# Reordering the second batch's gate and normalisation steps on the Vector and Pool queues

A Trainium2 kernel in raw Bass, reviewed for correctness before it was run.

## The reference

~~~python
import numpy as np
import jax
import jax.numpy as jnp
def _softmax(x, axis=-1):
    return jax.nn.softmax(x, axis=axis)
def _gelu(x):
    return jax.nn.gelu(x, approximate=True)
def _silu(x):
    return jax.nn.silu(x)
def _sigmoid(x):
    return jax.nn.sigmoid(x)
def _layernorm(x, axis=-1, eps=1e-05):
    m = jnp.mean(x, axis=axis, keepdims=True)
    v = jnp.var(x, axis=axis, keepdims=True)
    return (x - m) / jnp.sqrt(v + eps)
def _scatter_add(tgt, idx, src, axis=0):
    return tgt.at[idx].add(src)
def _segment_sum(src, seg, n):
    return jax.ops.segment_sum(src, seg, n)
kernel_name = 'mk_xattn_seq_d1_seqx_r4_473709'
def setup_inputs(seed: int=0):
    np.random.seed(seed)
    _w = jnp.asarray
    def _rec_inputs():
        import jax
        import jax.numpy as jnp
        _rk = jax.random.key(seed)
        x = -0.000125 + 0.9999 * jax.random.normal(jax.random.fold_in(_rk, 1), (2, 512, 512), jnp.float32)
        _lenS = 512 - jax.random.randint(jax.random.fold_in(_rk, 7), (2,), 0, max(1, 512 // 4) + 1, jnp.int32)
        _lenS2 = 1024 - jax.random.randint(jax.random.fold_in(_rk, 8), (2,), 0, max(1, 1024 // 4) + 1, jnp.int32)
        _ctx_1024P = jax.random.normal(jax.random.fold_in(_rk, 11), (2, 16, 256), jnp.float32)
        _ctx_1024c = jax.random.dirichlet(jax.random.fold_in(_rk, 511), 0.3 * jnp.ones((16,), jnp.float32), (2, 1024))
        _ctx_1024t = jnp.einsum('bsk,bkd->bsd', _ctx_1024c, _ctx_1024P)
        _ctx_1024t = _ctx_1024t * jax.lax.rsqrt(jnp.mean(jnp.square(_ctx_1024t)) + 1e-12) * 0.953939
        ctx_1024 = 4.13588e-05 + 0.999923 * (_ctx_1024t + 0.3 * jax.random.normal(jax.random.fold_in(_rk, 611), (2, 1024, 256), jnp.float32))
        return (x, ctx_1024)
    x, ctx_1024 = _rec_inputs()
    def _L0_xattn_setup():
        import jax, jax.numpy as jnp
        import numpy as np
        EPS = 1e-06
        def _rmsnorm(x, w):
            var = jnp.mean(jnp.square(x), axis=-1, keepdims=True)
            return x * jax.lax.rsqrt(var + EPS) * w
        key = jax.random.key(seed)
        ks = jax.random.split(key, 6)
        B, N, M = (4, 1024, 512)
        d_model, memory_dim = (512, 256)
        hidden_states = jax.random.normal(ks[0], (B, N, d_model), dtype=jnp.float32)
        memory = jax.random.normal(ks[1], (B, M, memory_dim), dtype=jnp.float32)
        W_mem = jax.random.normal(ks[2], (d_model, memory_dim), dtype=jnp.float32) / np.sqrt(memory_dim)
        W_gate = jax.random.normal(ks[3], (d_model, 2 * d_model), dtype=jnp.float32) / np.sqrt(2 * d_model)
        b_gate = jax.random.normal(ks[4], (d_model,), dtype=jnp.float32) * 0.01
        norm_w = jnp.ones((d_model,), dtype=jnp.float32)
        return {'hidden_states': hidden_states, 'memory': memory, 'W_mem': W_mem, 'W_gate': W_gate, 'b_gate': b_gate, 'norm_w': norm_w}
    _L0_xattn_all = _L0_xattn_setup()
    _L0_xattn_in = {k: v for k, v in _L0_xattn_all.items() if k in ('W_mem', 'W_gate', 'b_gate', 'norm_w')}
    del _L0_xattn_all
    return {'x': x, 'ctx_1024': ctx_1024, 'L0_xattn_W_mem': _L0_xattn_in['W_mem'], 'L0_xattn_W_gate': _L0_xattn_in['W_gate'], 'L0_xattn_b_gate': _L0_xattn_in['b_gate'], 'L0_xattn_norm_w': _L0_xattn_in['norm_w']}
def reference(x, ctx_1024, L0_xattn_W_mem, L0_xattn_W_gate, L0_xattn_b_gate, L0_xattn_norm_w):
    import jax
    import jax.numpy as jnp
    def _L0_xattn_ref(hidden_states, memory, W_mem, W_gate, b_gate, norm_w):
        import jax, jax.numpy as jnp
        import numpy as np
        EPS = 1e-06
        def _rmsnorm(x, w):
            var = jnp.mean(jnp.square(x), axis=-1, keepdims=True)
            return x * jax.lax.rsqrt(var + EPS) * w
        D = hidden_states.shape[-1]
        memory_proj = jnp.einsum('bme,de->bmd', memory, W_mem)
        scores = jnp.einsum('bnd,bmd->bnm', hidden_states, memory_proj) / jnp.sqrt(jnp.float32(D))
        attn = jax.nn.softmax(scores, axis=-1)
        memory_context = jnp.einsum('bnm,bmd->bnd', attn, memory_proj)
        gate_input = jnp.concatenate([hidden_states, memory_context], axis=-1)
        gate = jax.nn.sigmoid(jnp.einsum('bnf,df->bnd', gate_input, W_gate) + b_gate)
        fused = hidden_states + gate * memory_context
        return _rmsnorm(fused, norm_w)
    x = _L0_xattn_ref(x, ctx_1024, L0_xattn_W_mem, L0_xattn_W_gate, L0_xattn_b_gate, L0_xattn_norm_w)
    return x
_drawn_inputs = setup_inputs
def setup_inputs(seed=0):
    import zlib
    import numpy as np
    out = dict(_drawn_inputs(seed))
    spreads = {'L0_xattn_norm_w': (1.0, 0.2)}
    factors = {'L0_xattn_b_gate': 53.777}
    for name, (base, spread) in spreads.items():
        noise = np.random.default_rng([zlib.crc32(name.encode()), seed]).standard_normal(out[name].shape)
        drawn = base * np.exp(spread * noise) if base else spread * noise
        out[name] = jnp.asarray(drawn.astype(out[name].dtype))
    for name, factor in factors.items():
        out[name] = (out[name] * factor).astype(out[name].dtype)
    return out
~~~

## The kernel before

This version passed the check below.

~~~python
import concourse.bass as bass
from concourse import mybir
from contextlib import ExitStack
def xattn_kernel(nc, xT, ctxT, ctxN, w_mem, w_memT, w_gateT, x_rows, b_gate, norm_w, out):
    f32 = mybir.dt.float32
    f32r = mybir.dt.float32r
    ALU = mybir.AluOpType
    ACT = mybir.ActivationFunctionType
    MAX_OF = bass.bass_isa.ReduceOp.max
    SUM_OF = bass.bass_isa.ReduceOp.add
    Q = 32
    P = 128
    B, _, KD, N = xT.shape
    KE, M = ctxT.shape[2:]
    KM = M // P
    D, E = KD * P, KE * P
    T = N // P
    BANK = 512
    SCALE = float(D) ** -0.5
    EPS = 1e-6
    RING = 7
    WARM = 35
    BANKS = 6
    assert N == BANK and D == BANK and M == 2 * BANK and KE == 2 and T == 4
    ctx = ExitStack()
    with ctx:
        def sb(name, shape, dt=f32):
            return ctx.enter_context(nc.sbuf_tensor(name, shape, dt))
        def pair(name, shape):
            return sb(name + "_hi", shape, f32r), sb(name + "_lo", shape, f32r)
        def sem(name):
            return ctx.enter_context(nc.semaphore(name))
        xT_s = pair("xT", [P, B, KD, N])
        ctxT_s = pair("ctxT", [P, KE, M])
        ctxN_s = pair("ctxN", [P, KM, E])
        wm_s = pair("wm", [P, KE, KD, P])
        wmT_s = pair("wmT", [P, KE, D])
        wgT_s = pair("wgT", [P, 2 * KD, D])
        qT_s = pair("qT", [P, KE, N])
        aT_s = [w[:, KD:KD + KE] for w in wgT_s]
        pT_s = pair("pT", [P, KM, N])
        wcT_s = [w[:].rearrange("p c k n -> p c (k n)") for w in wm_s]
        ring = sb("ring", [P, RING, BANK])
        scores_sb = sb("scores_sb", [P, KM, N])
        top = sb("top", [P, N])
        shift = sb("shift", [P, N])
        warm = sb("warm", [P, P], mybir.dt.bfloat16)
        one = sb("one", [P, 1])
        table = sb("table", [P, 1])
        bias = sb("bias", [P, D])
        gain = sb("gain", [P, D])
        xr = sb("xr", [P, 2, D])
        gx = sb("gx", [P, 2, D])
        gate = sb("gate", [P, 2, D])
        res = sb("res", [P, 2, D])
        inv_sum = sb("inv_sum", [P, B * T])
        half_inv = sb("half_inv", [P, B * T])
        mean_sq = sb("mean_sq", [P, B * T + 1])
        rstd = sb("rstd", [P, B * T])
        neg_half = sb("neg_half", [P, 1])
        wide = ctx.enter_context(nc.psum_tensor("wide", [P, BANKS, BANK], f32))
        acc = ctx.enter_context(nc.psum_tensor("acc", [P, 2, BANK], f32))
        blocks = []
        index_of = {}
        def block(key, src, operand, *place):
            hi, lo = (o[(slice(None), *place)] for o in operand)
            index_of[key] = len(blocks)
            blocks.append((src, hi, lo, key))
        def wm_block(c, half):
            ks = slice(half * KD // 2, (half + 1) * KD // 2)
            block(("wm", c, half), w_mem[:, c, ks], wm_s, c, ks)
        def xT_block(b, k):
            block(("xT", b, k), xT[b, :, k], xT_s, b, k)
        def ctxT_block(b, c, h):
            cols = slice(h * BANK, (h + 1) * BANK)
            block(("ctxT", b, c, h), ctxT[b, :, c, cols], ctxT_s, c, cols)
        def ctxN_block(b, j):
            rows = slice(2 * j, 2 * j + 2)
            block(("ctxN", b, j), ctxN[b, :, rows], ctxN_s, rows)
        def wgT_block(k):
            block(("wgT", k), w_gateT[:, k], wgT_s, k)
        wm_block(0, 0)
        xT_block(0, 0)
        xT_block(0, 1)
        wm_block(1, 0)
        wm_block(0, 1)
        xT_block(0, 2)
        xT_block(0, 3)
        wm_block(1, 1)
        for h in range(2):
            for c in range(KE):
                ctxT_block(0, c, h)
        for k in range(KD):
            xT_block(1, k)
        for k in range(KD, 2 * KD):
            wgT_block(k)
        for j in range(KM // 2):
            ctxN_block(0, j)
        for h in range(2):
            for c in range(KE):
                ctxT_block(1, c, h)
        for k in range(KD):
            wgT_block(k)
        for c in range(KE):
            block(("wmT", c), w_memT[:, c], wmT_s, c)
        for j in range(KM // 2):
            ctxN_block(1, j)
        NB = len(blocks)
        LAST = B * T - 1
        HALVES = (slice(0, D // 2), slice(D // 2, D))
        def slot(i):
            hi = blocks[i][1]
            if len(hi.shape) == 2:
                return ring[:, i % RING, 0:hi.shape[1]]
            a, c = hi.shape[1:]
            return ring[:, i % RING, 0:a * c].rearrange("p (a c) -> p a c", a=a)
        ON_DVE = set(range(0, 12)) | {13, 15, 17} | set(range(20, 28))
        HI_ON_DVE = {20, 21}
        dve_hi = [i for i in range(NB) if i in HI_ON_DVE]
        act_hi = [i for i in range(NB) if i not in HI_ON_DVE]
        dve_lo = [i for i in range(NB) if i in ON_DVE]
        pool_lo = [i for i in range(NB) if i not in ON_DVE]
        loaded = [sem(f"loaded{i}") for i in range(NB)]
        vec_loaded = sem("vec_loaded")
        x_loaded = [sem(f"x_loaded{i}") for i in range(2)]
        stored = [sem(f"stored{i}") for i in range(2)]
        warm_set = sem("warm_set")
        one_set = sem("one_set")
        neg_half_set = sem("neg_half_set")
        act_ready = sem("act_ready")
        hi_act = sem("hi_act")
        hi_dve = sem("hi_dve")
        lo_dve = sem("lo_dve")
        lo_pool = sem("lo_pool")
        q_sum = sem("q_sum")
        scores_sum = sem("scores_sum")
        wc_sum = sem("wc_sum")
        a_sum = sem("a_sum")
        gx_sum = sem("gx_sum")
        ga_sum = sem("ga_sum")
        mc_sum = sem("mc_sum")
        q_hi, q_lo = sem("q_hi"), sem("q_lo")
        copied = sem("copied")
        maxed = sem("maxed")
        shift_set = sem("shift_set")
        shifted = sem("shifted")
        exped = sem("exped")
        pT_hi = sem("pT_hi")
        pT_lo = sem("pT_lo")
        summed = sem("summed")
        total_set = sem("total_set")
        total_turned = sem("total_turned")
        wc_hi, wc_lo = sem("wc_hi"), sem("wc_lo")
        a_hi, a_lo = sem("a_hi"), sem("a_lo")
        inv_done = sem("inv_done")
        half_done = sem("half_done")
        gx_done = sem("gx_done")
        arg_done = sem("arg_done")
        tanh_done = sem("tanh_done")
        gated = sem("gated")
        fused = sem("fused")
        ga_half, mc_half = sem("ga_half"), sem("mc_half")
        gated_half, fused_half = sem("gated_half"), sem("fused_half")
        gained, last_gained = sem("gained"), sem("last_gained")
        mean_done = sem("mean_done")
        rstd_done = sem("rstd_done")
        res_done = sem("res_done")
        last_res = sem("last_res")
        def nth_tile(b, t):
            return T * b + t + 1
        def nth_score(b, k):
            return KM * b + k + 1
        def nth_join(b, k):
            return (KM - 1) * b + k
        def nth_chunk(b, c):
            return KE * b + c + 1
        def gx_before(j):
            return {T: (T, T + 1), T + 1: ()}.get(j, (j,))
        uses = [("scores", 0, k) for k in range(KM)] + [("wc", c) for c in range(KE)]
        uses += [("scores", 1, k) for k in range(KM)]
        for j in range(LAST):
            uses += [("gx", n) for n in gx_before(j)] + [("ga", j), ("mc", j)]
        uses += [("gx", LAST)] + [(use, LAST, h) for use in ("ga", "mc") for h in range(2)]
        def bank(*use):
            return uses.index(use) % BANKS
        def wait_bank(eng, *use):
            n = uses.index(use) - BANKS
            if n < 0:
                return
            kind, i = uses[n][0:2]
            if kind == "scores":
                eng.wait_ge(copied, nth_score(i, uses[n][2]))
            else:
                eng.wait_ge({"wc": wc_lo, "gx": gx_done, "ga": arg_done, "mc": gated}[kind],
                            i + 1)
        def wait_hi(eng, i):
            if i in HI_ON_DVE:
                eng.wait_ge(hi_dve, dve_hi.index(i) + 1)
            else:
                eng.wait_ge(hi_act, act_hi.index(i) + 1)
        def wait_lo(eng, i):
            if i in ON_DVE:
                eng.wait_ge(lo_dve, dve_lo.index(i) + 1)
            else:
                eng.wait_ge(lo_pool, pool_lo.index(i) + 1)
        def wait_place(eng, key):
            if key[0:2] == ("ctxT", 1):
                eng.wait_ge(scores_sum, nth_score(0, KM - 1))
            if key[0:2] == ("ctxN", 1):
                eng.wait_ge(a_sum, nth_chunk(0, KE - 1))
        block_ctx = ctx.enter_context(nc.Block())
        @block_ctx.sync
        def _(sp):
            def load_x(j):
                sp.dma_start(xr[:, j % 2], x_rows[j]).then_inc(x_loaded[j % 2], 16)
            for i, (src, _, _, key) in enumerate(blocks):
                if i >= RING:
                    wait_hi(sp, i - RING)
                    wait_lo(sp, i - RING)
                sp.dma_start(slot(i), src).then_inc(loaded[i], 16)
                if key == ("xT", 1, KD - 1):
                    sp.dma_start(bias[:], b_gate.partition_broadcast(P)).then_inc(vec_loaded, 16)
                    sp.dma_start(gain[:], norm_w.partition_broadcast(P)).then_inc(vec_loaded, 16)
                if key == ("wgT", 0):
                    load_x(0)
                    load_x(1)
            for j in range(LAST):
                sp.wait_ge(res_done, j + 1)
                sp.dma_start(out[j], res[:, j % 2]).then_inc(stored[j % 2], 16)
                if j + 2 < B * T:
                    load_x(j + 2)
            sp.wait_ge(last_res, 1)
            sp.dma_start(out[LAST], res[:, LAST % 2]).then_inc(stored[LAST % 2], 16)
            for done in stored:
                sp.wait_ge(done, 16 * B * T // 2)
        @block_ctx.gpsimd
        def _(pool):
            nc.gpsimd.memset(neg_half[:], -0.5).then_inc(neg_half_set, 1)
            def split_lo(i):
                _, hi, lo, key = blocks[i]
                wait_hi(pool, i)
                wait_place(pool, key)
                nc.gpsimd.tensor_tensor(lo, slot(i), hi.bitcast(f32), ALU.subtract).then_inc(lo_pool, 1)
            def maximum(b):
                pool.wait_ge(maxed, nth_join(b, KM - 1))
                if b:
                    pool.wait_ge(total_turned, b)
                nc.gpsimd.partition_all_reduce(shift[:], top[:], P, MAX_OF).then_inc(shift_set, 1)
                pool.wait_ge(shift_set, b + 1)
            def add_probs(b, k):
                pool.wait_ge(exped, nth_score(b, k))
                if k >= 2:
                    pool.wait_ge(summed, nth_join(b, k - 1))
                nc.gpsimd.tensor_tensor(top[:], scores_sb[:, 0] if k == 1 else top[:], scores_sb[:, k],
                                        ALU.add).then_inc(summed, 1)
            def total(b):
                pool.wait_ge(summed, nth_join(b, KM - 1))
                pool.wait_ge(shifted, nth_score(b, KM - 1))
                nc.gpsimd.partition_all_reduce(shift[:], top[:], P, SUM_OF).then_inc(total_set, 1)
            def gain_rows(j):
                pool.wait_ge(fused, j + 1)
                if j == 0:
                    pool.wait_ge(vec_loaded, 32)
                if j >= 2:
                    pool.wait_ge(stored[j % 2], 16 * (j // 2))
                nc.gpsimd.tensor_tensor(res[:, j % 2], gate[:, j % 2], gain[:], ALU.mult)\
                    .then_inc(gained, 1)
            def norm_factor(j):
                pool.wait_ge(mean_done, j + 1 + (j == LAST))
                col = slice(j, j + 1)
                nc.gpsimd.tensor_tensor(rstd[:, col], mean_sq[:, j + (j == LAST):j + (j == LAST) + 1],
                                        neg_half[:], ALU.pow).then_inc(rstd_done, 1)
            for i in (12, 14, 16, 18, 19):
                split_lo(i)
            maximum(0)
            for k in range(1, KM):
                add_probs(0, k)
            total(0)
            for i in range(28, NB):
                split_lo(i)
            maximum(1)
            pool.wait_ge(neg_half_set, 1)
            add_probs(1, 1)
            for j in range(T):
                gain_rows(j)
                norm_factor(j)
                for k in range(2 * j + 2, min(2 * j + 4, KM)):
                    add_probs(1, k)
            total(1)
            for j in range(T, LAST):
                gain_rows(j)
                norm_factor(j)
            norm_factor(LAST)
        @block_ctx.scalar
        def _(act):
            act.wait_ge(one_set, 1)
            nc.scalar.activation(table[:], one[:], ACT.Exp).then_inc(act_ready, 1)
            def split_hi(*ids):
                for i in ids:
                    _, hi, _, key = blocks[i]
                    act.wait_ge(loaded[i], 16)
                    wait_place(act, key)
                    nc.scalar.activation(hi, slot(i), ACT.Copy).then_inc(hi_act, 1)
            def query_hi(b, c):
                act.wait_ge(q_sum, nth_chunk(b, c))
                if b:
                    act.wait_ge(scores_sum, nth_score(b - 1, KM - 1))
                nc.scalar.activation(qT_s[0][:, c], acc[:, c], ACT.Copy, scale=SCALE).then_inc(q_hi, 1)
            def copy_scores(b, k):
                act.wait_ge(scores_sum, nth_score(b, k))
                if b:
                    act.wait_ge(pT_lo, nth_score(b - 1, k))
                    act.wait_ge(summed, nth_join(b - 1, max(k, 1)))
                nc.scalar.activation(scores_sb[:, k], wide[:, bank("scores", b, k)], ACT.Copy)\
                    .then_inc(copied, 1)
            def probabilities(b, k):
                act.wait_ge(shifted, nth_score(b, k))
                nc.scalar.activation(scores_sb[:, k], scores_sb[:, k], ACT.Exp).then_inc(exped, 1)
                act.wait_ge(exped, nth_score(b, k))
                if b and k == 0:
                    act.wait_ge(a_sum, nth_chunk(b - 1, KE - 1))
                nc.scalar.activation(pT_s[0][:, k], scores_sb[:, k], ACT.Copy).then_inc(pT_hi, 1)
            def weight_hi(c):
                act.wait_ge(wc_sum, c + 1)
                nc.scalar.activation(wcT_s[0][:, c], wide[:, bank("wc", c)], ACT.Copy).then_inc(wc_hi, 1)
            def attended_hi(b, c):
                act.wait_ge(a_sum, nth_chunk(b, c))
                if b:
                    act.wait_ge(mc_sum, nth_tile(b - 1, T - 1))
                nc.scalar.activation(aT_s[0][:, c], acc[:, c], ACT.Copy).then_inc(a_hi, 1)
            def gate_tanh(j):
                act.wait_ge(arg_done, j + 1)
                nc.scalar.activation(gate[:, j % 2], gate[:, j % 2], ACT.Tanh, scale=0.5)\
                    .then_inc(tanh_done, 1)
            def normalize(j):
                act.wait_ge(gained, j + 1)
                act.wait_ge(rstd_done, j + 1)
                nc.scalar.activation(res[:, j % 2], res[:, j % 2], ACT.Copy,
                                     scale=rstd[:, j:j + 1]).then_inc(res_done, 1)
            split_hi(0, 1, 2, 3, 4, 5, 6, 7, 8, 9)
            query_hi(0, 0)
            split_hi(10)
            query_hi(0, 1)
            split_hi(11, 12, 13)
            for k in range(KM):
                copy_scores(0, k)
                if k < 6:
                    split_hi(14 + k)
            split_hi(22, 23)
            query_hi(1, 0)
            split_hi(24, 25, 26)
            query_hi(1, 1)
            split_hi(27, 28)
            probabilities(0, 0)
            probabilities(0, 1)
            split_hi(29)
            probabilities(0, 2)
            weight_hi(0)
            probabilities(0, 3)
            probabilities(0, 4)
            weight_hi(1)
            probabilities(0, 5)
            split_hi(30)
            probabilities(0, 6)
            split_hi(31)
            probabilities(0, 7)
            split_hi(32, 33)
            attended_hi(0, 0)
            attended_hi(0, 1)
            for k in range(KM):
                copy_scores(1, k)
                if k < 4:
                    split_hi(34 + k)
            gate_tanh(0)
            probabilities(1, 0)
            probabilities(1, 1)
            for j in range(1, T - 1):
                probabilities(1, 2 * j)
                gate_tanh(j)
                normalize(j - 1)
                probabilities(1, 2 * j + 1)
            probabilities(1, KM - 2)
            probabilities(1, KM - 1)
            gate_tanh(T - 1)
            normalize(T - 2)
            attended_hi(1, 0)
            attended_hi(1, 1)
            normalize(T - 1)
            for j in range(T, LAST):
                gate_tanh(j)
                if j < LAST - 1:
                    normalize(j)
            for h, cols in enumerate(HALVES):
                act.wait_ge(arg_done, LAST + h + 1)
                nc.scalar.activation(gate[:, LAST % 2, cols], gate[:, LAST % 2, cols], ACT.Tanh, scale=0.5)\
                    .then_inc(tanh_done, 1)
            normalize(LAST - 1)
        @block_ctx.vector
        def _(dve):
            nc.vector.memset(warm[:].bitcast(mybir.dt.uint32), 0).then_inc(warm_set, 1)
            nc.vector.memset(one[:], 1.0).then_inc(one_set, 1)
            def split(*ids):
                for i in ids:
                    _, hi, _, key = blocks[i]
                    dve.wait_ge(loaded[i], 16)
                    wait_place(dve, key)
                    nc.vector.tensor_copy(hi, slot(i)).then_inc(hi_dve, 1)
                split_lo(*ids)
            def split_lo(*ids):
                for i in ids:
                    _, hi, lo, key = blocks[i]
                    wait_hi(dve, i)
                    wait_place(dve, key)
                    nc.vector.tensor_tensor(lo, slot(i), hi.bitcast(f32), ALU.subtract).then_inc(lo_dve, 1)
            def query_lo(b, c):
                dve.wait_ge(q_hi, nth_chunk(b, c))
                nc.vector.scalar_tensor_tensor(out=qT_s[1][:, c], in0=acc[:, c], scalar=SCALE,
                                               in1=qT_s[0][:, c].bitcast(f32), op0=ALU.mult,
                                               op1=ALU.subtract).then_inc(q_lo, 1)
            def running_max(b, k):
                dve.wait_ge(copied, nth_score(b, k))
                if k == 1:
                    if b:
                        dve.wait_ge(inv_done, b * P // Q)
                else:
                    dve.wait_ge(maxed, nth_join(b, k - 1))
                nc.vector.tensor_tensor(top[:], scores_sb[:, k],
                                        scores_sb[:, 0] if k == 1 else top[:], ALU.max).then_inc(maxed, 1)
            def shift_scores(b, k):
                dve.wait_ge(shift_set, b + 1)
                dve.wait_ge(copied, nth_score(b, k))
                nc.vector.tensor_tensor(scores_sb[:, k], scores_sb[:, k], shift[:], ALU.subtract)\
                    .then_inc(shifted, 1)
            def probs_lo(b, k):
                dve.wait_ge(pT_hi, nth_score(b, k))
                nc.vector.tensor_tensor(pT_s[1][:, k], scores_sb[:, k], pT_s[0][:, k].bitcast(f32),
                                        ALU.subtract).then_inc(pT_lo, 1)
            def weight_lo(c):
                dve.wait_ge(wc_hi, c + 1)
                nc.vector.tensor_tensor(wcT_s[1][:, c], wide[:, bank("wc", c)], wcT_s[0][:, c].bitcast(f32),
                                        ALU.subtract).then_inc(wc_lo, 1)
            def attended_lo(b, c):
                dve.wait_ge(a_hi, nth_chunk(b, c))
                nc.vector.tensor_tensor(aT_s[1][:, c], acc[:, c], aT_s[0][:, c].bitcast(f32),
                                        ALU.subtract).then_inc(a_lo, 1)
            def inverses(b):
                cols = slice(T * b, T * b + T)
                dve.wait_ge(total_set, b + 1)
                nc.vector.transpose(top[:], shift[:]).then_inc(total_turned, 1)
                dve.wait_ge(total_turned, b + 1)
                by_tile = top[:].rearrange("p (t n) -> p t n", t=T)
                for q in range(P // Q):
                    rows = slice(q * Q, (q + 1) * Q)
                    nc.vector.reciprocal(inv_sum[rows, cols], by_tile[rows, :, q * Q]).then_inc(inv_done, 1)
                dve.wait_ge(inv_done, (b + 1) * P // Q)
                nc.vector.tensor_scalar(half_inv[:, cols], inv_sum[:, cols], 0.5, None, ALU.mult)\
                    .then_inc(half_done, 1)
            def gate_x(b, t):
                j = T * b + t
                if j == 0:
                    dve.wait_ge(vec_loaded, 32)
                dve.wait_ge(gx_sum, j + 1)
                nc.vector.tensor_tensor(gx[:, j % 2], wide[:, bank("gx", j)], bias[:], ALU.add)\
                    .then_inc(gx_done, 1)
            def gate_arg(b, t):
                j = T * b + t
                dve.wait_ge(gx_done, j + 1)
                dve.wait_ge(ga_sum, j + 1)
                if j >= 2:
                    dve.wait_ge(gained, j - 1)
                    dve.wait_ge(mean_done, j - 1)
                nc.vector.scalar_tensor_tensor(out=gate[:, j % 2], in0=wide[:, bank("ga", j)],
                                               scalar=inv_sum[:, j:j + 1], in1=gx[:, j % 2],
                                               op0=ALU.mult, op1=ALU.add).then_inc(arg_done, 1)
            def gated_context(b, t):
                j = T * b + t
                dve.wait_ge(tanh_done, j + 1)
                dve.wait_ge(mc_sum, j + 1)
                nc.vector.scalar_tensor_tensor(out=gate[:, j % 2], in0=gate[:, j % 2], scalar=1.0,
                                               in1=wide[:, bank("mc", j)], op0=ALU.add,
                                               op1=ALU.mult).then_inc(gated, 1)
            def fuse(b, t):
                j = T * b + t
                dve.wait_ge(gated, j + 1)
                dve.wait_ge(half_done, b + 1)
                dve.wait_ge(x_loaded[j % 2], 16 * (j // 2 + 1))
                nc.vector.scalar_tensor_tensor(out=gate[:, j % 2], in0=gate[:, j % 2],
                                               scalar=half_inv[:, j:j + 1], in1=xr[:, j % 2],
                                               op0=ALU.mult, op1=ALU.add).then_inc(fused, 1)
            def mean_square(j):
                dve.wait_ge(fused, j + 1)
                nc.vector.tensor_tensor_reduce(gx[:, j % 2], gate[:, j % 2], gate[:, j % 2], 1.0 / D, EPS,
                                               ALU.mult, ALU.add, mean_sq[:, j:j + 1]).then_inc(mean_done, 1)
            def finish(b, t):
                gated_context(b, t)
                fuse(b, t)
                mean_square(T * b + t)
            def finish_last():
                n = LAST % 2
                dve.wait_ge(gx_done, LAST + 1)
                dve.wait_ge(gained, LAST - 1)
                for h, cols in enumerate(HALVES):
                    dve.wait_ge(ga_half, h + 1)
                    nc.vector.scalar_tensor_tensor(out=gate[:, n, cols],
                                                   in0=wide[:, bank("ga", LAST, h), cols],
                                                   scalar=inv_sum[:, LAST:], in1=gx[:, n, cols],
                                                   op0=ALU.mult, op1=ALU.add).then_inc(arg_done, 1)
                dve.wait_ge(x_loaded[n], 16 * (LAST // 2 + 1))
                def gated_half_row(h, cols):
                    dve.wait_ge(tanh_done, LAST + h + 1)
                    dve.wait_ge(mc_half, h + 1)
                    nc.vector.scalar_tensor_tensor(out=gate[:, n, cols], in0=gate[:, n, cols],
                                                   scalar=1.0, in1=wide[:, bank("mc", LAST, h), cols],
                                                   op0=ALU.add, op1=ALU.mult).then_inc(gated_half, 1)
                def fused_half_row(h, cols):
                    dve.wait_ge(gated_half, h + 1)
                    nc.vector.scalar_tensor_tensor(out=gate[:, n, cols], in0=gate[:, n, cols],
                                                   scalar=half_inv[:, LAST:], in1=xr[:, n, cols],
                                                   op0=ALU.mult, op1=ALU.add).then_inc(fused_half, 1)
                def mean_half(h, cols, start):
                    dve.wait_ge(fused_half, h + 1)
                    if h:
                        dve.wait_ge(mean_done, LAST + 1)
                    nc.vector.tensor_tensor_reduce(gx[:, n, cols], gate[:, n, cols], gate[:, n, cols],
                                                   1.0 / D, start, ALU.mult, ALU.add,
                                                   mean_sq[:, LAST + h:LAST + h + 1]).then_inc(mean_done, 1)
                gated_half_row(0, HALVES[0])
                fused_half_row(0, HALVES[0])
                gated_half_row(1, HALVES[1])
                mean_half(0, HALVES[0], EPS)
                fused_half_row(1, HALVES[1])
                mean_half(1, HALVES[1], mean_sq[:, LAST:LAST + 1])
                dve.wait_ge(stored[n], 16 * (LAST // 2))
                nc.vector.tensor_tensor(res[:, n], gate[:, n], gain[:], ALU.mult).then_inc(last_gained, 1)
                dve.wait_ge(last_gained, 1)
                dve.wait_ge(rstd_done, LAST + 1)
                nc.vector.tensor_scalar(res[:, n], res[:, n], rstd[:, LAST:], None, ALU.mult)\
                    .then_inc(last_res, 1)
            split_lo(0, 1, 2, 3, 4, 5, 6, 7, 8, 9)
            query_lo(0, 0)
            split_lo(10)
            query_lo(0, 1)
            split_lo(11, 13)
            running_max(0, 1)
            running_max(0, 2)
            split_lo(15)
            running_max(0, 3)
            split_lo(17)
            running_max(0, 4)
            split(20)
            running_max(0, 5)
            split(21)
            running_max(0, 6)
            running_max(0, 7)
            split_lo(22, 23)
            query_lo(1, 0)
            split_lo(24, 25)
            query_lo(1, 1)
            shift_scores(0, 0)
            shift_scores(0, 1)
            shift_scores(0, 2)
            split_lo(26)
            probs_lo(0, 0)
            shift_scores(0, 3)
            probs_lo(0, 1)
            shift_scores(0, 4)
            weight_lo(0)
            probs_lo(0, 2)
            shift_scores(0, 5)
            probs_lo(0, 3)
            shift_scores(0, 6)
            probs_lo(0, 4)
            weight_lo(1)
            shift_scores(0, 7)
            probs_lo(0, 5)
            probs_lo(0, 6)
            probs_lo(0, 7)
            split_lo(27)
            attended_lo(0, 0)
            attended_lo(0, 1)
            inverses(0)
            for k in range(1, KM):
                running_max(1, k)
            gate_x(0, 0)
            gate_arg(0, 0)
            shift_scores(1, 0)
            shift_scores(1, 1)
            finish(0, 0)
            for t in range(1, T - 1):
                probs_lo(1, 2 * t - 2)
                gate_x(0, t)
                shift_scores(1, 2 * t)
                gate_arg(0, t)
                probs_lo(1, 2 * t - 1)
                shift_scores(1, 2 * t + 1)
                finish(0, t)
            probs_lo(1, KM - 4)
            shift_scores(1, KM - 2)
            gate_x(0, T - 1)
            shift_scores(1, KM - 1)
            gate_arg(0, T - 1)
            probs_lo(1, KM - 3)
            probs_lo(1, KM - 2)
            probs_lo(1, KM - 1)
            finish(0, T - 1)
            attended_lo(1, 0)
            attended_lo(1, 1)
            for t in range(T - 1):
                gate_x(1, t)
                if t == 0:
                    inverses(1)
                gate_arg(1, t)
                finish(1, t)
            gate_x(1, T - 1)
            finish_last()
        @block_ctx.tensor
        def _(pe):
            HI, LO = 0, 1
            PASSES = ((HI, HI), (HI, LO), (LO, HI))
            def keep_warm(n):
                for _ in range(n):
                    nc.tensor.matmul(wide[:, BANKS - 1, 0:P], warm[:], warm[:], start=True, stop=True)
            def product(psum, terms, done):
                n = 0
                for left, right in PASSES:
                    for stationary, moving, wait in terms:
                        if (left, right) == (HI, HI) and wait is not None:
                            wait(HI)
                        if (left, right) == (HI, LO) and wait is not None:
                            wait(LO)
                        last = nc.tensor.matmul(psum, stationary(left), moving(right), start=(n == 0),
                                                stop=(n == 3 * len(terms) - 1))
                        n += 1
                last.then_inc(done, 1)
            def input_wait(key):
                def wait(half):
                    if half == HI:
                        wait_hi(pe, index_of[key])
                    else:
                        wait_lo(pe, index_of[key])
                return wait
            def queries(b, c, ks):
                if b and ks[0] == 0:
                    pe.wait_ge(q_lo, nth_chunk(b - 1, c))
                for k in ks:
                    wm_i, xT_i = index_of["wm", c, 2 * k // KD], index_of["xT", b, k]
                    for left, right in ((HI, HI), (LO, HI), (HI, LO)):
                        if (left, right) == (HI, HI):
                            wait_hi(pe, wm_i)
                            wait_hi(pe, xT_i)
                        elif left == LO:
                            wait_lo(pe, wm_i)
                        else:
                            wait_lo(pe, xT_i)
                        last = nc.tensor.matmul(acc[:, c], wm_s[left][:, c, k], xT_s[right][:, b, k],
                                                start=(k == 0 and (left, right) == (HI, HI)),
                                                stop=(k == KD - 1 and (left, right) == (HI, LO)))
                if ks[-1] == KD - 1:
                    last.then_inc(q_sum, 1)
            def scores(b, *ks):
                for c in range(KE):
                    for k in ks:
                        if c == 0:
                            wait_bank(pe, "scores", b, k)
                        i = index_of["ctxT", b, c, k * P // BANK]
                        first = k * P % BANK == 0
                        for left, right in ((HI, HI), (LO, HI), (HI, LO)):
                            if (left, right) == (HI, HI) and first:
                                wait_hi(pe, i)
                                pe.wait_ge(q_hi, nth_chunk(b, c))
                            if left == LO and first:
                                wait_lo(pe, i)
                            if right == LO and first:
                                pe.wait_ge(q_lo, nth_chunk(b, c))
                            last = nc.tensor.matmul(wide[:, bank("scores", b, k)],
                                                    ctxT_s[left][:, c, k * P:(k + 1) * P],
                                                    qT_s[right][:, c],
                                                    start=(c == 0 and (left, right) == (HI, HI)),
                                                    stop=(c == KE - 1 and right == LO))
                        if c == KE - 1:
                            last.then_inc(scores_sum, 1)
            def gate_weights(c):
                wait_bank(pe, "wc", c)
                product(wide[:, bank("wc", c)],
                        [(lambda s, k=k: wm_s[s][:, c, k], lambda s, k=k: wgT_s[s][:, KD + k],
                          input_wait(("wgT", KD + k))) for k in range(KD)], wc_sum)
            def attended(b):
                if b == 0:
                    pe.wait_ge(q_lo, nth_chunk(1, KE - 1))
                else:
                    pe.wait_ge(a_lo, nth_chunk(b - 1, KE - 1))
                for k in range(KM):
                    ctx_i = index_of["ctxN", b, k // 2]
                    for left, right in ((HI, HI), (LO, HI), (HI, LO)):
                        if (left, right) == (HI, HI):
                            wait_hi(pe, ctx_i)
                            pe.wait_ge(pT_hi, nth_score(b, k))
                        elif left == LO:
                            wait_lo(pe, ctx_i)
                        else:
                            pe.wait_ge(pT_lo, nth_score(b, k))
                        for c in range(KE):
                            last = nc.tensor.matmul(acc[:, c], ctxN_s[left][:, k, c * P:(c + 1) * P],
                                                    pT_s[right][:, k],
                                                    start=(k == 0 and (left, right) == (HI, HI)),
                                                    stop=(k == KM - 1 and right == LO))
                            if k == KM - 1 and right == LO:
                                last.then_inc(a_sum, 1)
            def gate_from_x(b, t):
                j = T * b + t
                wait_bank(pe, "gx", j)
                rows = slice(t * P, (t + 1) * P)
                product(wide[:, bank("gx", j)],
                        [(lambda s, k=k: xT_s[s][:, b, k, rows], lambda s, k=k: wgT_s[s][:, k],
                          input_wait(("wgT", k)) if j == 0 else None) for k in range(KD)], gx_sum)
            def from_attended(b, t):
                j = T * b + t
                rows = slice(t * P, (t + 1) * P)
                if t == 0:
                    pe.wait_ge(a_lo, nth_chunk(b, KE - 1))
                if j == 0:
                    pe.wait_ge(wc_lo, KE)
                whole = slice(0, D)
                for use, weights, done, done_half in (("ga", wcT_s, ga_sum, ga_half),
                                                      ("mc", wmT_s, mc_sum, mc_half)):
                    for h, cols in enumerate(HALVES if j == LAST else (whole,)):
                        key = (use, j, h) if j == LAST else (use, j)
                        wait_bank(pe, *key)
                        product(wide[:, bank(*key), cols],
                                [(lambda s, c=c: aT_s[s][:, c, rows], lambda s, c=c: weights[s][:, c, cols],
                                  input_wait(("wmT", c)) if j == 0 and use == "mc" else None)
                                 for c in range(KE)], done_half if j == LAST else done)
            pe.wait_ge(warm_set, 1)
            keep_warm(WARM)
            halves = (range(0, KD // 2), range(KD // 2, KD))
            for ks in halves:
                for c in range(KE):
                    queries(0, c, ks)
            scores(0, 0, 1, 2)
            for k in range(3, KM):
                scores(0, k)
            queries(1, 0, range(KD))
            queries(1, 1, range(KD))
            gate_weights(0)
            gate_weights(1)
            attended(0)
            for k in range(KM):
                scores(1, k)
            for j in range(B * T):
                if j == T:
                    attended(1)
                for n in gx_before(j):
                    gate_from_x(n // T, n % T)
                from_attended(j // T, j % T)
def kernel(x, ctx_1024, L0_xattn_W_mem, L0_xattn_W_gate, L0_xattn_b_gate, L0_xattn_norm_w):
    import numpy as np
    import concourse.bacc as bacc
    from concourse.bass_utils import run_bass_kernel_spmd
    P = 128
    x, mem, wm, wg = (np.asarray(a) for a in (x, ctx_1024, L0_xattn_W_mem, L0_xattn_W_gate))
    B, N, D = x.shape
    M, E = mem.shape[1:]
    KD, KE, KM = D // P, E // P, M // P
    arrays = {
        "xT": x.reshape(B, N, KD, P).transpose(0, 3, 2, 1),
        "ctxT": mem.reshape(B, M, KE, P).transpose(0, 3, 2, 1),
        "ctxN": mem.reshape(B, KM, P, E).transpose(0, 2, 1, 3),
        "w_mem": wm.reshape(KD, P, KE, P).transpose(1, 2, 0, 3),
        "w_memT": wm.reshape(D, KE, P).transpose(2, 1, 0),
        "w_gateT": wg.reshape(D, 2 * KD, P).transpose(2, 1, 0),
        "x_rows": x.reshape(B * N // P, P, D),
        "b_gate": np.asarray(L0_xattn_b_gate),
        "norm_w": np.asarray(L0_xattn_norm_w),
    }
    arrays = {name: np.ascontiguousarray(a) for name, a in arrays.items()}
    nc = bacc.Bacc("TRN2", target_bir_lowering=False, num_devices=1)
    args = [nc.dram_tensor(name, a.shape, mybir.dt.from_np(a.dtype), kind="ExternalInput").ap()
            for name, a in arrays.items()]
    out = nc.dram_tensor("out", (B * N // P, P, D), mybir.dt.float32, kind="ExternalOutput").ap()
    xattn_kernel(nc, *args, out)
    r = run_bass_kernel_spmd(nc, [arrays], core_ids=[0])
    return r.results[0]["out"].reshape(B, N, D)
~~~

## The change

The second batch's tail should start sooner and leave fewer gaps on the Vector engine. Pool runs `total(1)` as soon as the last probabilities are added, ahead of row tile 3's gain and norm work. Vector takes `inverses(1)` before any batch-1 gate work. After tile 4, each tile's `gate_x` is issued one tile ahead, between `gate_arg` and `finish` of the tile before, so it fills the time in which Scalar computes the tanh.

~~~diff
--- before.py
+++ after.py
@@ -280,15 +280,15 @@
                 split_lo(i)
             maximum(1)
             pool.wait_ge(neg_half_set, 1)
             add_probs(1, 1)
-            for j in range(T):
+            for j in range(T - 1):
                 gain_rows(j)
                 norm_factor(j)
-                for k in range(2 * j + 2, min(2 * j + 4, KM)):
+                for k in (2 * j + 2, 2 * j + 3):
                     add_probs(1, k)
             total(1)
-            for j in range(T, LAST):
+            for j in range(T - 1, LAST):
                 gain_rows(j)
                 norm_factor(j)
             norm_factor(LAST)
         @block_ctx.scalar
@@ -604,15 +604,14 @@
             probs_lo(1, KM - 1)
             finish(0, T - 1)
             attended_lo(1, 0)
             attended_lo(1, 1)
+            inverses(1)
+            gate_x(1, 0)
             for t in range(T - 1):
-                gate_x(1, t)
-                if t == 0:
-                    inverses(1)
                 gate_arg(1, t)
+                gate_x(1, t + 1)
                 finish(1, t)
-            gate_x(1, T - 1)
             finish_last()
         @block_ctx.tensor
         def _(pe):
             HI, LO = 0, 1
~~~

## The check

The check is the build for the chip, then a run in the instruction-level simulator with its race detector on. The run must end, and the outputs must be finite and agree with the reference within bounds. The ways it can end:

A. it passes
B. a data race: two accesses to the same memory (SBUF, PSUM or DRAM) that nothing orders, a PSUM bank conflict among them
C. a semaphore race: a wait that different increments can meet, or an increment or clear that is not ordered with a wait and can change what the wait sees
D. deadlock or hang: instructions wait on each other for ever, whether the build finds the cycle, the simulator stops, or the run times out
E. NaN or inf turns up in an output or on the way
F. wrong values: finite, but they differ from the reference by more than the check allows
G. a read of memory that was never written or still holds another tile's data, or an access out of bounds
H. the build refuses the kernel: no space, an operand or instruction that the hardware rules do not allow, or a check of the builder such as low-precision accumulation
I. the chip stops the program with an error

## The review, before the run

**Pool order.** The old loop added k = 2,3 / 4,5 / 6,7 / none. The new loop adds the same six in three trips, then runs `total(1)`, then `gain_rows(3)`. `summed` still reaches 14 before `total(1)`. `gained` and `rstd_done` still rise in tile order.

**Deadlock.** `inverses(1)` needs `total_set` 2. That needs `summed` 14, `shifted` 16 and `gain_rows(0..2)`.
- `gain_rows(2)` needs the store of tile 0, hence `normalize(0)`, which Scalar runs before `probabilities(1, 3)`.
- Scalar's `normalize(3)` waits for `gained` 4, now behind `total(1)`. What `total(1)` needs from Scalar, the probabilities included, Scalar has already issued.
- No cycle found.

**PSUM banks.** From `uses`, gx4=30, gx5=31, mc4=33, gx6=36 and gx7=39.
- gx6 reuses gx4's bank and waits for `gx_done` 5. gx7 reuses mc4's bank and waits for `gated` 5. ga6 reuses gx5's bank and waits for `gx_done` 6.
- Each is met by Vector work issued before the `gate_x` or `gate_arg` that needs the product. `gx_done`, `arg_done` and `gated` still count in tile order.

**`top`, `shift`, `inv_sum`.** The transpose waits for `total_set`, after Pool's last use of `top`. The half-inverse waits for `inv_done` 8, so `gate_arg(1, 0)` reads finished values. Safe.

**`gate`, `res`, `xr`.** `gate_arg(j)` waits for `gained` and `mean_done` at j-1. `finish_last` waits for `gx_done` 8, and `gate_x` of tile 7 follows `mean_square(5)`. Later stores and loads keep their waits. Safe.

**`gx`: least trust.** It has two slots, `j % 2`, and, before `finish_last`, two writers on Vector. `gate_x` writes the sum. `mean_square(j)` writes its elementwise product to the same `gx[:, j % 2]` as scratch. The new order is:

gate_x 4, gate_arg 4, gate_x 5, finish 4, gate_arg 5, gate_x 6, finish 5, gate_arg 6, gate_x 7, finish 6.

`mean_square(4)`, the end of finish 4, writes `gx[:, 0]`. `gate_x` for tile 6 writes `gx[:, 0]` again with only `gate_arg(5)` between. The waits in that stretch are:
- `gx_done` 6: signalled by gate_x 5, which now precedes `mean_square(4)`.
- `ga_sum` 6: PE, whose bank waits reach only earlier Vector steps.
- `gained` 4: tile 3.
- `mean_done` 4: `mean_square(0..3)`, one short of tile 4.
- `gx_sum` 7: PE, whose chain reaches only `gx_done` 5, `arg_done` 4 and `gated` 4.

None shows `mean_square(4)` finished. It would take `mean_done` 5 before tile 6's write. Tile 7 against `mean_square(5)` on slot 1 is the same: `gate_arg(6)` asks for `mean_done` 5, while 6 is needed.

Previously gate_x 5 followed `mean_square(4)`, so the `gx_done` wait in `gate_arg(5)` covered it, as did the own-engine waits inside finish 5. The move removes both.

Tile 5 against `mean_square(3)` is safe: `inverses(1)` and the `gx_done` 5 wait stand between.

**Does a same-engine write pair count?** In-order Vector execution would very probably give right values, so wrong numbers are unlikely. The kernel nevertheless carries waits for same-engine overwrites: `dve.wait_ge(mean_done, j - 1)` before rewriting `gate`, and `dve.wait_ge(inv_done, b * P // Q)` before rewriting `top`. The Trainium skill's VectorE page says the drain between ops is not a data-visibility fence. A detector that orders accesses only through semaphores would report this pair. The remaining chance of a pass is that it treats same-queue write-after-write as ordered.

**Numerics, shapes, uninitialised reads.** Operands, formulas and slices are unchanged, and every read still follows its producer.

Chances: A 0.32, B 0.61, C 0.02, D 0.02, E 0.005, F 0.015, G 0.005, H 0.003, I 0.002.

Forecast: B.

## The result

The version failed with a data race.

~~~text
RaceCondition: Single-core race (core 0)
WRITE(gx) without proper synchronization with prior op WRITE(gx) which is DVE instruction #125, but this WRITE is only synchronized with DVE instructions through #124.
Prior Instruction I-862 : DVE TENSOR_TENSOR_REDUCE wait:S[fused]>=5 out=[dt.float32@gx_set:[[1024, 128], [1, 512]], dt.float32@mean_sq_set+4:[[9, 128], [1, 1]]] in=[dt.float32@gate_set:[[1024, 128], [1, 512]], dt.float32@gate_set:[[1024, 128], [1, 512]], 0.000001, 0.001953125] isa_opcode=174 verify=True op_name=TENSOR_TENSOR_REDUCE rd1_en=True subdim=0 shape=CustomDveShape.TTSS imm2=0.0 row=1 perf_max=0 stateful=False 
Current Instruction I-869 : DVE TensorTensor wait:S[gx_sum]>=7 out=[dt.float32@gx_set:[[1024, 128], [1, 512]]] in=[dt.float32@wide_set:[[3072, 128], [1, 512]], dt.float32@bias_set:[[512, 128], [1, 512]]] op=AluOpType.add  update:S[gx_done]++1
~~~

## The repair

A later version passed the same check. Against the failing version:

~~~diff
--- before.py
+++ after.py
@@ -459,6 +459,8 @@
                 j = T * b + t
                 if j == 0:
                     dve.wait_ge(vec_loaded, 32)
+                if j >= 2:
+                    dve.wait_ge(mean_done, j - 1)
                 dve.wait_ge(gx_sum, j + 1)
                 nc.vector.tensor_tensor(gx[:, j % 2], wide[:, bank("gx", j)], bias[:], ALU.add)\
                     .then_inc(gx_done, 1)
@@ -468,7 +470,6 @@
                 dve.wait_ge(ga_sum, j + 1)
                 if j >= 2:
                     dve.wait_ge(gained, j - 1)
-                    dve.wait_ge(mean_done, j - 1)
                 nc.vector.scalar_tensor_tensor(out=gate[:, j % 2], in0=wide[:, bank("ga", j)],
                                                scalar=inv_sum[:, j:j + 1], in1=gx[:, j % 2],
                                                op0=ALU.mult, op1=ALU.add).then_inc(arg_done, 1)
~~~

## Which parts matter

Each of these was run through the same check:

- only the part of the repair at lines 462 to 462 (from `dve.wait_ge(gx_sum, j + 1)`) of the failing version: passed the check
- only the part of the repair at lines 471 to 471 (from `dve.wait_ge(mean_done, j - 1)`) of the failing version: failed with a data race, as before

## Why

**The fault.** `gx` has two slots, `j % 2`, and, before `finish_last` (whose `mean_half` also writes it), two writers on Vector. `gate_x(j)` writes the gate sum into `gx[:, j % 2]`. `mean_square(j)` writes its elementwise product into the same slot as scratch. It needs only the accumulated column `mean_sq[:, j:j + 1]`, and no code reads the scratch.

The change moved `gate_x(1, t + 1)` between `gate_arg(1, t)` and `finish(1, t)`. The Vector order becomes gate_x 4, gate_arg 4, gate_x 5, finish 4, gate_arg 5, gate_x 6, finish 5, and so on. `finish` of tile 4 ends with `mean_square(4)`, which writes slot 0. Two instructions later, waits aside, `gate_x` of tile 6 writes slot 0 again.

**The tool's pair.** The prior instruction waits `fused>=5`, and `mean_square(j)` waits for `j + 1`, so it is `mean_square(4)`. Its second output, `mean_sq_set+4`, agrees. The current instruction waits `gx_sum>=7`, so it is `gate_x` of tile 6.

The Vector waits after `mean_square(4)` and before that write are:
- `gx_done` 6, raised by gate_x 5, which now stands before `mean_square(4)`;
- `ga_sum` 6 and `gx_sum` 7 from PE, whose bank waits reach only earlier Vector steps;
- `gained` 4, which is tile 3;
- `mean_done` 4, which is `mean_square(0..3)`, one short.

None of them shows that #125 has finished. "Only synchronized with DVE instructions through #124" fits `fuse` of tile 4. `mean_square(4)` itself waits for `fused` 5, so everything later in the queue is ordered after that step; that wait does not order it after `mean_square(4)` itself.

In the version before, gate_x 5 followed `mean_square(4)`. The `gx_done` 6 wait in `gate_arg(5)` then covered the scratch write, as did the waits on `gated` 6 and `fused` 6 in finish 5. The ordering was a by-product of instruction order, and the move removed it.

**The repair.** The added lines in `gate_x` are:

`if j >= 2:` / `dve.wait_ge(mean_done, j - 1)`

The increment number j - 1 of `mean_done` belongs to `mean_square(j - 2)`, the previous scratch writer of that slot. For tile 6 the wait is `mean_done` 5 and for tile 7 it is 6. Each increment comes from an instruction earlier in the same queue, so the wait cannot hang. This part alone passed the check. It is a cure and not a silencing, because the second write now starts only after the first has signalled completion.

The other hunk removes the same wait from `gate_arg`. There it kept `gate[:, j % 2]` from being overwritten while `mean_square(j - 2)` still read it. With the wait in `gate_x(j)`, which precedes `gate_arg(j)` in the queue, it is redundant. That hunk alone still failed with a data race, so it has no part in the cure.

The Pool reordering and the earlier `inverses(1)` have nothing to do with the fault. Both stay in the version that passed.

**Not settled.** The message names only the slot 0 pair. Tile 7 against `mean_square(5)` on slot 1 has the same gap by the same count, but no message shows it. The message of the removal-only run is not printed, so its pair is unknown. Giving `mean_square` a scratch buffer of its own would also separate the two writers; that was not run.

## On a chip

Nothing shown proves harm: if the scratch write landed after the sum, `gate_arg` of tile 6 would read squares, but Vector runs its queue in order and `gate_arg(5)` lies between the two writes. The Trainium skill's VectorE page denies that the drain is a visibility fence, yet its measurements are of read-after-write, and there one intervening Vector op removed the staleness. Write after write is not measured there, so wrong values on a chip are unlikely but not excluded.

## The review in hindsight

The forecast was right, and the review named the exact pair: `mean_square(4)` against `gate_x` for tile 6 on `gx[:, 0]`. The deciding step was to notice that `gx` has a second writer, the scratch output of `mean_square`. The review then wrote out the new Vector order and listed every wait in between with its value.

The sentence "`mean_done` 4: `mean_square(0..3)`, one short of tile 4" gives the missing count. "It would take `mean_done` 5 before tile 6's write" is what the repair adds. The review also saw that `gx_done` 6 had covered the pair only while gate_x 5 came after `mean_square(4)`.

Its one open doubt was whether the detector treats two writes of one engine as ordered. It leaned towards a race by pointing to `dve.wait_ge(mean_done, j - 1)` and `dve.wait_ge(inv_done, b * P // Q)`, waits the kernel already carries for same-engine overwrites of `gate` and `top`, and it left 0.32 for a pass. The run confirmed that such a pair counts.

## What to carry to other kernels

When an instruction is hoisted one step ahead in a queue, list every writer of its output slot, including elementwise outputs that serve only as scratch for a reduction. For each slot reuse, find the wait that proves the last writer finished, and check its number. A completion count raised by the hoisted instruction no longer covers work that now comes after it. This race detector reported two writes of one slot on one engine: waits stood between them, but none proved that the first write had finished.
